# A change to a kernel

A Trainium2 kernel in Tile. Each change is traced through the code before it is run; then its result is given, and at the end why.

## The inputs

From the reference program:

~~~python
kernel_name = 'mk_hybrid_d2_jaxref_r8_9a4760'
~~~

The reference program's inputs, by name, type and shape:

~~~text
L0_attn_a_x: float32 [2, 512, 512]
L0_attn_a_Wq_d: float32 [512, 12]
L0_attn_a_bq_d: float32 [12]
L0_attn_a_W_qk: float32 [12, 128]
L0_attn_a_b_qk: float32 [128]
L0_attn_a_Wkv_d: float32 [512, 4]
L0_attn_a_bkv_d: float32 [4]
L0_attn_a_Wv_u: float32 [4, 512]
L0_attn_a_bv_u: float32 [512]
L0_attn_a_Wo: float32 [512, 512]
L0_attn_a_bo: float32 [512]
L0_attn_b_Wq: float32 [4096, 512]
L0_attn_b_Wkr: float32 [512, 512]
L0_attn_b_Wdk: float32 [512, 512]
L0_attn_b_Wupk: float32 [512, 512]
L0_attn_b_Wupv: float32 [1024, 512]
L0_attn_b_Wo: float32 [512, 4096]
L0_ffn_weight: float32 [512, 512]
L0_ffn_bias: float32 [512]
L0_ffn_lora_A: float32 [3, 16, 512]
L0_ffn_lora_B: float32 [3, 512, 16]
L0_ffn_lora_start_indices: int32 [4]
L1_attn_a_wq_a: float32 [192, 512]
L1_attn_a_q_norm_w: float32 [192]
L1_attn_a_wq_b: float32 [6144, 192]
L1_attn_a_wkv_a: float32 [128, 512]
L1_attn_a_kv_norm_w: float32 [64]
L1_attn_a_wkv_b: float32 [8192, 64]
L1_attn_a_wo: float32 [512, 4096]
L1_attn_b_qkv_w: float32 [512, 1536]
L1_attn_b_qkv_b: float32 [1536]
L1_attn_b_out_w: float32 [512, 512]
L1_attn_b_out_b: float32 [512]
L1_ffn_W_base: float32 [512, 512]
L1_ffn_b_base: float32 [512]
L1_ffn_W_router: float32 [8, 512]
L1_ffn_A: float32 [8, 16, 512]
L1_ffn_B: float32 [8, 512, 16]
~~~

## The kernel

This version passes the check below. Parts that the changes do not touch are left out, as marked.

~~~python
from contextlib import ExitStack
import numpy as np
import concourse.bass as bass
import concourse.tile as tile
from concourse import mybir
from concourse._compat import with_exitstack
from concourse.masks import make_identity
F32 = mybir.dt.float32
F32R = mybir.dt.float32r
I32 = mybir.dt.int32
AF = mybir.ActivationFunctionType
ALU = mybir.AluOpType
AX = mybir.AxisListType
B, S, D = 2, 512, 512
P = 128
NT = S // P
KC = D // P
NTILES = B * NT
H = 32
class Block:
# ... lines 21 to 31 left out
        self.held = None
# ... lines 33 to 66 left out
    def load(self, src, shape, tag, bufs=None, dtype=F32, pool=None):
# ... lines 68 to 110 left out
            self.tc.tile_pool(name="held", bufs=1, space=bass.MemoryType.PSUM)
        )
        self.held = psum.tile([P, 8, 512], F32, tag="held", name="held")
# ... lines 114 to 116 left out
        self.held = None
# ... lines 118 to 120 left out
    def sm(self, width, tag, bufs=None):
# ... lines 122 to 137 left out
    def centred(self, t, bias=None, known=None):
# ... lines 139 to 141 left out
        self.latest = nc.vector.tensor_scalar(
# ... lines 143 to 155 left out
        at = self.PLACE[t % NT] if back else t % NT
# ... lines 157 to 170 left out
    def add_to_x(self, t, ps):
        self.latest = self.nc.vector.tensor_tensor(self.x[t], ps, self.x[t], ALU.add).ins
# ... lines 173 to 177 left out
    def exponents(self, q, keys, probs):
        nc = self.nc
        total = self.sm(NT, "total")
        for qt in range(NT):
# ... lines 182 to 184 left out
            for i in range(4):
                at = self.PLACE[qt] * P + 32 * i
                a, b = (lo + 32 * i, hi) if qt % 2 else (lo, hi - P + 32 * i + 32)
                nc.tensor.matmul(
                    ps[32 * i : 32 * i + 32, a - lo : b - lo],
                    q[:, at : at + 32],
                    keys[:, a:b],
# ... lines 192 to 261 left out
        for r in range(4):
            for i in range(4):
                self.nc.sync.dma_start(
                    out=blocks[32 * i : 32 * i + 32, :, r], in_=v[32 * r : 32 * r + 32]
                )
    @staticmethod
    def run_ordered(n, lead, order, score, maxima, transposed, values, after, opening, extra):
        scores = iter([(u, j, g) for u in range(n) for j in (0, 3, 1, 2) for g in (0, 2, 1, 3)])
        for i in range(lead):
            score(*next(scores))
        for u in range(-1, n):
            left = [(j, g) for j in range(NT) for g in (1, 3, 0, 2)] if u >= 0 else []
            for step in order if u >= 0 else opening:
                if step == "S":
                    at = next(scores, None)
                    if at:
                        score(*at)
                elif step == "X":
                    extra()
                elif step == "T" and left:
                    transposed(u, *left.pop(0))
                elif step == "M" and u + 1 < n:
                    maxima(u + 1)
                elif step == "|" and u > 0:
                    after(u - 1)
            if u >= 0:
                values(u)
        after(n - 1)
    @staticmethod
    def in_order(n, order, do):
        steps = [(s[0], int(s[1]), int(s[2]), int(s[3:])) if s != "|" else s for s in order.split()]
        for p in range(-3, n + 3):
            for step in steps:
                if step == "|":
                    if p > -3:
                        do(p, step)
                elif 0 <= p + step[3] < n:
                    do(p + step[3], *step[:3])
def attn_latent_small(k, a):
    nc, tc = k.nc, k.tc
    with ExitStack() as ctx:
        lp = ctx.enter_context(tc.tile_pool(name="a", bufs=2))
        one = lambda shape, tag, dtype=F32: lp.tile(shape, dtype, tag=tag, name=tag, bufs=1)
        wqd = k.load(a["a_wqd"], [P, KC, P], "w3", 6)
        wkvd = k.load(a["a_wkvd"], [P, KC, P], "w3", 6)
        wqk = k.load(a["a_wqk"], [P, 8, P], "w8", 5)
        bqd = k.load(a["a_bqd"], [P, 1], "a_bqd", 1, pool=lp)
        bkvc = k.load(a["a_bkvc"], [P, 1], "a_bkvc", 1, pool=lp)
        low = k.load(a["c_low"], [P, 4], "c_low", 1, pool=lp)
        k.load_x(1)
        wvT = k.load(a["a_wvT"], [P, KC, 4], "a_wvT", 1, pool=lp)
        own = k.load(a["c_own"], [P, KC, H], "c_own", 1, pool=lp)
        bvu = k.load(a["a_bvu"], [P, KC], "a_bvu", 1, pool=lp)
        wo = k.load(a["a_wo"], [P, KC, D], "w8", 5)
        bo = k.load_row(a["a_bo"], D, "bias")
        HIGH, LOW = 4, 17
        rest = one([P, P], "rest", F32R)
        unit = one([P, P], "unit", F32R)
        nm = [one([P, NT, P], f"nm{i}") for i in range(2)]
        keys = [one([P, S], f"keys{b}", F32R) for b in range(B)]
        qs = [one([P, 8, S], f"qs{b}", F32R) for b in range(B)]
        vals = [one([P, NT, 4, 32], f"vals{b}") for b in range(B)]
        folded = one([P, D], "folded")
        def fills():
            nc.gpsimd.tensor_scalar(rest, k.ident, low[:, 1:2], 1.0, ALU.mult, ALU.mult)
            nc.gpsimd.memset(nm[0], 0.0)
            nc.gpsimd.tensor_copy(unit, k.ident)
            for t in (nm[1], *vals):
                nc.gpsimd.memset(t, 0.0)
        def chained(ps, pairs):
            for i, (lhsT, rhs) in enumerate(pairs):
                nc.tensor.matmul(ps, lhsT, rhs, start=(i == 0), stop=(i == len(pairs) - 1))
                yield 1
        def halved(engine, out, full, at, tag="high"):
            top = lp.tile(list(out.shape), F32R, tag=tag, name="high", bufs=1 if tag != "high" else None)
            engine.tensor_scalar(top, full, low[:, at : at + 1], 1.0, ALU.mult, ALU.mult)
            return engine.tensor_tensor(out, full, top.bitcast(F32), ALU.add).ins
        fulls, cqs = {}, {}
        def latents(b):
            ps = k.turn()
# ... lines 342 to 348 stand in the diff
            full = one([P, S], "full")
            nc.vector.tensor_scalar(full, ps, bqd, 0.5, ALU.add, ALU.mult)
            cqs[b] = one([P, S], "cq", F32R)
            halved(nc.gpsimd if b else nc.vector, cqs[b], full, 2)
        def head(b, t):
            ps = k.turn()
            nc.tensor.matmul(ps, wqks[:, t], cqs[b], start=True, stop=True)
            if (b, t) == (0, 0):
                top = lp.tile([P, S], F32R, tag="high", name="high")
                nc.scalar.copy(top, ps)
                yield 1
                k.correct(ps, rest, top)
# ... lines 361 to 367 stand in the diff
        def latent_values(b):
            tp = k.turn()
            for t in range(NT):
                nc.tensor.transpose(tp[:, bass.ts(t, P)], fulls[b][:, bass.ts(t, P)], k.ident)
            part = tp.rearrange("p (t d) -> p t d", t=NT)[:, :, 0:5]
            for i in range(4):
                to = vals[b][:, :, i, 5 * i : 5 * i + 5]
                k.latest = nc.vector.tensor_copy(to, part).ins
            yield 1
        normal = {}
        def centre(*ts, bias=None):
            for t in ts:
                normal[t] = k.centred(t, bias and bias(), known.pop(t, None))
            yield 0
        def put(t, back=False):
# ... lines 383 to 389 stand in the diff
                wvT.unsqueeze(2).broadcast_to([P, KC, H, 4]),
                ALU.mult,
            )
            yield 0
            ps = k.turn()
            yield from chained(
                ps, [(wv_diag[:, c].rearrange("p h d -> p (h d)"), wo[:, c]) for c in range(KC)]
            )
            nc.scalar.copy(folded, ps)
        added = []
        def fold_bias():
            bv_rep = one([P, KC, P], "wv_diag")
            nc.vector.tensor_copy(bv_rep, bvu.unsqueeze(2).broadcast_to([P, KC, P]))
            yield 0
            ps = k.turn()
            yield from chained(ps, [(bv_rep[:, c], wo[:, c]) for c in range(KC)])
            bias = one([P, D], "bias_all")
            nc.vector.tensor_tensor(bias, ps, bo, ALU.add)
            added.append(bias)
        def add(t):
            with tc.issue_after(k.pooled):
                k.add_bias(t, added[0])
            yield 1
        quartets = [(b, half, i) for b in range(B) for half in range(2) for i in range(4)]
        last = len(quartets) - 1
        qm, probs, raws, ctxs = {}, {}, {}, {}
        rows = [slice(32 * g, 32 * g + 32) for g in range(4)]
        turns = {"S": 0, "T": 0}
        banks = {"S": (0, 1, 2), "T": (3, 4, 5)}
        of_values, other = 6, (7,)
        def own_bank(kind):
            turns[kind] = (turns[kind] + 1) % 3
            return k.held[:, banks[kind][turns[kind]]]
        def score(u, qt, g):
            b, half, i = quartets[u]
            ps = own_bank("S")
            nc.tensor.matmul(
                ps,
                qs[b][rows[g], 4 * half + i, bass.ts(qt, P)],
                keys[b][rows[g]],
                start=True,
                stop=True,
            )
            at = 32 * g + HIGH
            k.latest = nc.vector.tensor_reduce(
                nm[u % 2][:, qt, at : at + 1], ps, AX.X, ALU.max, negate=True
            ).ins
        def split(u):
            every = nm[u % 2].rearrange("p t (g e) -> p t g e", g=4)
            top = lp.tile([P, NT, 4], F32R, tag="top", name="top")
            nc.gpsimd.tensor_copy(top, every[:, :, :, HIGH])
            k.pooled = nc.gpsimd.tensor_tensor(
                every[:, :, :, LOW], every[:, :, :, HIGH], top.bitcast(F32), ALU.subtract
            ).ins
        def maxima(u, apart=False):
            b, half, i = quartets[u]
            tp = k.turn() if apart else own_bank("S")
            for qt in range(NT):
                nc.tensor.transpose(tp[:, bass.ts(qt, P)], nm[u % 2][:, qt], k.ident)
            k.correct(tp, unit, qs[b][:, 4 * half + i])
            t = lp.tile([P, S], F32R, tag="qm", name="qm")
            nc.scalar.copy(t, tp)
            qm[u] = t
        def transposed(u, kc, g):
            b, half, i = quartets[u]
            if (u, kc) not in probs:
                odd = kc % 2
                probs[u, kc] = lp.tile([P, 4, S], F32, tag="pT", name="pt") if odd else k.other()
            ps = own_bank("T")
            nc.tensor.matmul(
                ps, keys[b][rows[g], bass.ts(kc, P)], qm[u][rows[g]], start=True, stop=True
            )
            nc.scalar.activation(probs[u, kc][:, g], ps, AF.Exp)
        def values(u, kc, lo=0, hi=S):
            b, half, i = quartets[u]
            acc = k.held[:, of_values]
            pt = probs[u, kc]
            for g in range(4):
                nc.tensor.matmul(
                    acc[rows[g], lo:hi],
                    vals[b][:, kc, i],
                    pt[:, g, lo:hi],
                    start=(i == 0 and kc == 0),
                    stop=(i == 3 and kc == NT - 1),
                )
            if hi < S:
                return
            probs.pop((u, kc))
            if i == 3 and kc == NT - 1:
                raws[u] = one([P, S], "raw")
                nc.scalar.copy(raws[u], acc)
                extra.extend(following(u))
        def divide(u):
            b, half, i = quartets[u]
            raw = raws.pop(u)
            tp = k.turn()
            for qt in range(NT):
                nc.tensor.transpose(tp[:, bass.ts(qt, P)], raw[:, bass.ts(qt, P)], k.ident)
            part = tp.rearrange("p (n s) -> p n s", s=32)[:, :, 0:20].rearrange(
                "p n (i e) -> p n i e", e=5
            )
            inv = k.sm(64, "inv_all", 2).rearrange("p (t g) -> p t g", t=16)
            nc.vector.reciprocal(inv, part[:, :, :, 4])
            if half == 0:
                ctxs[b] = one([P, 2, 16, 4, 4], "ctx")
            nc.vector.tensor_tensor(
                ctxs[b][:, half],
                part[:, :, :, 0:4],
                inv.unsqueeze(3).broadcast_to([P, 16, 4, 4]),
                ALU.mult,
            )
            yield 1
        def project(u):
            b = quartets[u][0]
            view = ctxs[b].rearrange("p e (t g) i d -> p t e (g i d)", g=4)
            flat = one([P, NT, P], "wv_diag")
            nc.gpsimd.tensor_copy(flat.rearrange("p t (e f) -> p t e f", e=2), view)
            yield 1
            tp = k.turn()
            for t in range(NT):
                nc.tensor.transpose(tp[:, bass.ts(t, P)], flat[:, t], k.ident)
            ctxT = one([P, S], "ctxT")
            nc.scalar.copy(ctxT, tp)
            yield 1
            for t in range(NT):
                ps = k.turn()
                nc.tensor.matmul(ps, ctxT[:, bass.ts(t, P)], folded, start=True, stop=True)
                k.add_to_x(b * NT + t, ps)
                yield 1
        blocks = []
        def begin():
            with tc.issue_after(k.latest):
                blocks.append(AdaptedBlock(k, a))
            yield 0
        def adapt(m):
            for b in range(B):
                fill(2, k.ring[-1])
                blocks[0].adapt(m, b)
                yield 1
        def keep():
            blocks[0].keep()
            yield 0
        def product(t):
            block, ps = blocks[0], k.turn()
            yield from chained(
                ps, [(k.xT[0][:, c, bass.ts(t, P)], block.adapted[0][:, c]) for c in range(KC)]
            )
            k.add_to_x(t, ps)
        def following(u):
            b, half, i = quartets[u]
            if half == 0:
                return [divide(u)]
            if b == 1:
                return [divide(u)] + tail() + [project(u)]
            bias = lambda: blocks[0].bias
            pairs = []
            for t in (0, 2):
                pairs += [centre(t, t + 1, bias=bias), adapt(t), adapt(t + 1), put(t), put(t + 1)]
            return (
                [divide(u), begin(), project(u)]
                + pairs
                + [keep()]
                + [product(0), product(1), centre(0, 1), product(2), product(3)]
                + [put(0, True), put(1, True), centre(2, 3)]
            )
        def tail():
            return [put(2, True), put(3, True)]
        scores = iter(
            [(u, qt, p) for u in range(len(quartets)) for qt in range(NT) for p in range(2)]
        )
        def next_scores():
            at = next(scores, None)
            if at:
                u, qt, p = at
                for g in (2 * p, 2 * p + 1):
                    score(u, qt, g)
                if (qt, p) == (NT - 1, 1):
                    split(u)
        def run(pieces):
            for piece in pieces:
                for _ in piece:
                    pass
        def fill(n, bank):
            for _ in range(n):
                nc.tensor.matmul(k.held[:, bank], unit, keys[0], start=True, stop=True)
        def slices(cost):
            if not extra:
                fill(3, k.ring[-1])
            with tc.issue_after(first):
                while extra and cost > 0:
                    done = next(extra[0], None)
                    if done is None:
                        extra.pop(0)
                    else:
                        cost -= done
        k.ring = k.EVERY
        with tc.manual_schedule(engines={mybir.EngineType.PE, mybir.EngineType.DVE}):
            k.warm(30)
            ahead = [k.statistics(t) for t in range(3)]
            centred = [k.centred(t, known=ahead[t]) for t in range(2)]
            ahead.append(k.statistics(3))
            for t in range(NT):
                if t == 2:
                    centred += [k.centred(i, known=ahead[i]) for i in (2, 3)]
                k.place(t, centred[t], k.turn)
                k.warm(10 if t % 2 else 5)
            with tc.issue_after(k.root):
                fills()
                k.masks()
            k.ring = (3, 4, 5, 7)
            wqks = k.w.tile([P, 8, P], F32R, tag="w8", name="wqks", bufs=5)
            top = k.w.tile([P, 8, P], F32R, tag="w8", name="high", bufs=5)
            nc.vector.tensor_scalar(top, wqk, low[:, 3:4], 1.0, ALU.mult, ALU.mult)
            nc.vector.tensor_tensor(wqks, wqk, top.bitcast(F32), ALU.add)
            known = {t: k.statistics(t) for t in range(NT, NTILES - 1)}
            run([queries(0)])
            known[NTILES - 1] = k.statistics(NTILES - 1)
            run([latents(0)])
            first = k.latest
            for _ in head(0, 0):
                k.warm(5)
# ... lines 611 to 620 stand in the diff
            for n in range(12):
                next_scores()
                slices(1)
                fill(2, of_values)
                if n == 7:
                    with tc.issue_after(k.latest):
                        adapter_coefficients(k, a)
                if n == 8:
                    maxima(0)
            run(extra)
            extra = later
            k.ring = other
            for u in range(len(quartets)):
                if u == last:
# ... lines 635 to 641 stand in the diff
                        moved = True
                    for g in (2, 3) if step % 2 == 0 else (0, 1):
                        transposed(u, step // 2, g)
                    if step == 6 and not light and u < last:
                        maxima(u + 1)
                        moved = True
                    if second:
                        values(*second.pop(), S // 2, S)
                    if step % 2 == 0 and len(behind) > 1:
                        at = behind.pop(0)
                        ends = (quartets[at[0]][2], at[1]) in ((0, 0), (3, NT - 1))
                        if light and step < 6 and not ends:
                            values(*at, 0, S // 2)
                            second.append(at)
                        else:
                            values(*at)
                        if u == last:
                            slices(1)
                    else:
                        slices(2 if u == last else 1)
                    if step % 2:
                        behind.append((u, step // 2))
            k.ring = (0, 1, 2, 3, 4, 5, 7)
            for at in behind:
                values(*at)
            run(extra)
        k.ring = k.EVERY
        return blocks[0]
def adapter_coefficients(k, a):
    nc = k.nc
    k.coef = k.const.tile([P, 1], F32, tag="coef", name="coef")
    starts = k.load_row(a["f0_starts"], 4, "f0_starts", dtype=I32)
    rows = k.load(a["c_lora"], [P, 4], "c_lora", 1)
    startf = k.sm(4, "startf", 1)
    nc.vector.tensor_copy(startf, starts)
    c = k.sm(4, "le", 1)
    nc.vector.tensor_scalar(c, startf, rows[:, 3:4], None, ALU.is_le)
    r = k.sm(3, "rank", 1)
    both = k.sm(2, "adapter", 1)
    nc.vector.tensor_tensor(both, c[:, 1:3], c[:, 2:4], ALU.mult)
    nc.vector.tensor_tensor(r[:, 0:2], c[:, 1:3], both, ALU.subtract)
    nc.vector.tensor_copy(r[:, 2:3], both[:, 1:2])
    nc.vector.tensor_tensor(r, r, rows[:, 0:3], ALU.mult)
    nc.vector.tensor_reduce(k.coef, r, AX.X, ALU.add)
class AdaptedBlock:
    R = 48
    def __init__(self, k, a):
        self.k = k
        self.w = k.load(a["f0_w"], [P, KC, D], "w8", 5)
        self.la = k.load(a["f0_a"], [P, D], "w3", 6)
        self.lb = k.load(a["f0_b"], [P, D], "w3", 6)
        self.bias = k.load_row(a["f0_bias"], D, "bias")
        k.nc.vector.tensor_scalar(self.la, self.la, k.coef, None, ALU.mult)
        self.adapted = self.buffers()
    def buffers(self):
        return [
            self.k.w.tile([P, KC, D], F32, tag="w8", name="adapted", bufs=5) for b in range(B)
        ]
    def keep(self):
        k = self.k
        self.kept = [
            k.dram.tile([P, KC, D], F32, tag=f"kept{b}", name=f"kept{b}") for b in range(B)
        ]
        for b in range(B):
            k.nc.gpsimd.dma_start(out=self.kept[b], in_=self.adapted[b])
    def again(self, bias):
        k = self.k
        self.adapted = self.buffers()
        for b in range(B):
            k.nc.sync.dma_start(out=self.adapted[b], in_=self.kept[b])
        self.bias = k.load_row(bias, D, "bias")
    def adapt(self, m, b):
        k, nc = self.k, self.k.nc
        own = slice(64 * b, 64 * b + self.R)
        ps = k.turn()
        nc.tensor.matmul(ps, self.la[own, bass.ts(m, P)], self.lb[own], start=True, stop=True)
        nc.vector.tensor_tensor(self.adapted[b][:, m], ps, self.w[:, m], ALU.add)
    def product(self, b, t):
        k = self.k
        ps = k.turn()
# ... lines 722 to 746 left out
        self.k, self.sums, self.apart, self.of = k, sums, apart, {}
        self.held = [
            k.w.tile([P, 3, D // 2], F32, tag="w3", name="wo_sum", bufs=6) for i in range(2)
        ]
# ... lines 751 to 768 left out
        self.of[key] = {
            1: pair(b11), 2: pair(b21), 3: pair(b22), 4: pair(t4), 5: pair(t1), 6: t2, 7: pair(t3)
        }
# ... lines 772 to 786 left out
        after = n in (5, 6)
# ... lines 788 to 801 left out
def attn_gqa(k, a, bound, block):
    nc, tc = k.nc, k.tc
    G, J = 8, 4
    with ExitStack() as ctx:
        lp = ctx.enter_context(tc.tile_pool(name="b", bufs=2))
        one = lambda shape, tag: lp.tile(shape, F32, tag=tag, name=tag, bufs=1)
        wdk = k.load(a["b_wdk"], [P, KC, D], "w8", 5)
        tables = {}
        for n in ("cosq", "sinq", "cosk", "sink"):
            tables[n] = one([P, S], n)
# ... lines 812 to 824 left out
        def latents(b, m):
            if m == 0:
                ckvT[b] = one([P, KC, S], "ckvT")
            ps = k.turn()
            k.chain(ps, [(wdk[:, c, bass.ts(m, P)], k.xT[b][:, c]) for c in range(KC)])
            nc.scalar.copy(ckvT[b][:, m], ps)
# ... lines 831 to 837 left out
        keys, vals = {}, {}
        def prepare_keys(m):
# ... lines 840 to 854 left out
            keys[m] = kt
        def prepare_values(m):
# ... lines 857 to 865 left out
            latest[m] = vt
        def spread_values(m):
            vals[m] = lp.tile([P, S // 32, P], F32, tag="vals", name="vals", bufs=1)
            k.spread(latest.pop(m), vals[m])
        latest, qs, ctxs = {}, {}, {}
        turned = one([P, J * k.WIDE], "turned")
        tokens = lambda b, c, n: k.xT[b][:, 2 * c : 2 * c + 2, bass.ts(n, S // 2)]
        heads = lambda m, i, r, c: w[m]["wq"][:, 2 * c : 2 * c + 2, bass.ts(2 * i + r, P)]
        ends = [s.rearrange("p c s -> p (c s)")[:, k.TRIANGLE :] for s in k.spare]
        xs = [one([P, 2, S // 2], f"x_sum{i}") for i in range(3)]
# ... lines 876 to 883 left out
        def weight_sums(m, i):
# ... lines 885 to 887 left out
            a11, a12, a21, a22 = (heads(m, i, r, c) for r in range(2) for c in range(2))
# ... lines 889 to 897 left out
        def queries(m, i, part):
            b = groups[m][1]
            a11, a12, diff, a22, both, less, last = ws[m, i]
            x = lambda c, n: tokens(b, c, n)
            add = lambda out, ps, sb: nc.vector.tensor_tensor(out, ps, sb, ALU.add)
            copies = ends[0][:, :S]
            if part == 0:
                ps = k.turn()
                product(ps[:, first], a11, x(0, 0))
                product(ps[:, second], both, xs[0])
                nc.scalar.copy(copies, ps)
            elif part == 1:
                q0, q1 = qs[m, 2 * i], qs[m, 2 * i + 1] = [
                    lp.tile([P, S], F32, tag="q", name="q", bufs=3) for r in range(2)
                ]
                ps = k.turn()
                product(ps[:, first], less, xs[1])
                product(ps[:, second], diff, xs[2])
                add(q0[:, second], ps[:, first], copies[:, first])
                add(q1[:, first], ps[:, second], q0[:, second])
                for out, of in ((q0[:, second], q0[:, second]), (q1[:, second], q1[:, first])):
                    nc.gpsimd.tensor_tensor(out, of, copies[:, second], ALU.add)
            else:
                pair = q0, q1 = qs[m, 2 * i], qs[m, 2 * i + 1]
                ps = k.turn()
                product(ps[:, first], a12, x(1, 0))
                product(ps[:, second], a22, xs[3])
                add(q0[:, first], ps[:, first], copies[:, first])
                add(q1[:, first], ps[:, second], q1[:, first])
                ps = k.turn()
                product(ps[:, first], last, x(1, 1))
                add(q0[:, second], ps[:, first], q0[:, second])
                for q in pair:
                    t2 = k.work.tile([P, S], F32, tag="xn", name="t2")
                    sin = tables["sinq"]
                    nc.vector.tensor_tensor(t2[0:64], q[64:128], sin[64:128], ALU.mult)
                    nc.vector.tensor_tensor(t2[64:128], q[0:64], sin[0:64], ALU.mult)
                    mul = nc.gpsimd if m else nc.vector
                    mul.tensor_tensor(q, q, tables["cosq"], ALU.mult)
                    k.pooled = nc.gpsimd.tensor_tensor(q, q, t2, ALU.add).ins
        def softmax(m, j):
            probs = k.other().rearrange("p t s -> p (t s)")
            k.normalise(probs, k.exponents(qs.pop((m, j)), keys[m], probs), range(NT))
            return probs
        def values(m):
# ... lines 943 to 945 left out
            c = ctxs[m] = lp.tile([P, J, S], F32, tag="ctxT", name="ctxT", bufs=1)
# ... lines 947 to 967 left out
        def beside(m, j):
# ... lines 969 to 980 left out
            if m == G - 1 and j < 2:
                latents(1, 2 * j)
                latents(1, 2 * j + 1)
# ... lines 984 to 1021 left out
        with tc.manual_schedule(engines={mybir.EngineType.PE}):
# ... lines 1023 to 1025 left out
            def put(pair):
                for t, xn in pair:
                    k.place(t, xn, k.turn)
            pair = centre(0)
            latents(0, 0)
            with tc.issue_after(k.root):
                weight_sums(0, 0)
            latents(0, 1)
            latents(0, 2)
            put(pair)
            pair = centre(1)
            latents(0, 3)
# ... lines 1038 to 1041 left out
            put(pair)
            for part in range(3):
                queries(0, 0, part)
# ... lines 1045 to 1047 left out
            for n in range(len(units) + J):
                m, i = divmod((n + 2) // 2, 2)
                more = m < len(groups)
                if more:
                    queries(m, i, 2 * (n % 2))
                if n < len(units):
                    probs[n] = softmax(*units[n])
                if more and n % 2 == 0:
                    queries(m, i, 1)
# ... lines 1057 to 1063 left out
def attn_mla(k, a):
# ... lines 1065 to 1068 left out
    with ExitStack() as ctx:
        lp = ctx.enter_context(tc.tile_pool(name="m", bufs=2))
        one = lambda shape, tag: lp.tile(shape, F32, tag=tag, name=tag, bufs=1)
        wa = k.load(a["m_wa"], [P, KC, QL + KL + 64], "w8", 5)
        cosq, sinq = one([P, S], "cosq"), one([P, S], "sinq")
# ... lines 1074 to 1088 left out
        lat0 = [one([P, S], f"lat0_{b}") for b in range(B)]
        lat1 = [one([P, S], f"lat1_{b}") for b in range(B)]
        kT = [one([P, S], f"kT{b}") for b in range(B)]
        vals = [one([P, S // 32, KL], f"vals{b}") for b in range(B)]
# ... lines 1093 to 1179 left out
        def fold_values(grp, heads):
            if heads[0] == 0:
                ms[grp] = lp.tile([P, J, D], F32, tag="fold", name="fold", bufs=1)
            for j in heads:
# ... lines 1184 to 1192 left out
        def queries(u):
            grp, b, h = u
            v = ws[grp][h // J]
            j = slice(h % J, h % J + 2)
            cols = lambda t: t.rearrange("p j c -> p (j c)")
            lat, pe = k.turn(), k.turn()
            nc.tensor.matmul(lat, cols(v["lat"][:, j]), lat0[b], start=True, stop=False)
            nc.tensor.matmul(pe, cols(v["pe"][:, j]), lat0[b], start=True, stop=False)
            for ps, half in ((lat, slice(0, 64)), (pe, slice(64, 128))):
                nc.tensor.matmul(
                    ps, cols(v["rest"][half, j]), lat1[b][half], start=False, stop=True
                )
            pes[u] = pe
            for e in range(2):
                q = qs[grp, b, h + e] = lp.tile([P, S], F32, tag="q", name="q", bufs=4)
                nc.scalar.mul(q[0:64], lat[64 * e : 64 * e + 64], scale)
        def rotate(u, add=nc.gpsimd):
# ... lines 1210 to 1215 left out
            def rest():
                add.tensor_tensor(t2, t2, sinq, ALU.mult)
                for e in range(2):
                    half = slice(64 * e, 64 * e + 64)
                    k.pooled = add.tensor_tensor(
                        qs[grp, b, h + e][64:128], t1[half], t2[half], ALU.add
# ... lines 1222 to 1227 left out
        def values(grp, b):
# ... lines 1229 to 1240 left out
            c = ctxs[grp, b] = lp.tile([P, J, S], F32, tag="ctxT", name="ctxT", bufs=1)
# ... lines 1242 to 1254 left out
        def beside(m, h):
# ... lines 1256 to 1261 left out
            if last and h == 0:
                rows.extend(k.centred(t) for t in range(2))
            if last and h == 1:
                for t in range(2):
                    k.place(t, rows[t], k.turn)
                rows.extend(k.centred(t) for t in range(2, NT))
# ... lines 1268 to 1287 left out
        def opening():
# ... lines 1289 to 1313 left out
            queries(units[0])
            rotate(units[0], nc.vector)()
            transposed(1, LAST[0])
            for n in range(E):
                pair = n % 2 == 0
                if pair:
                    queries(units[n + 2])
# ... lines 1321 to 1343 left out
        with tc.manual_schedule(engines=engines):
            for n in range(E, len(units) + E):
                m, h = divmod(n, E)
                pair = n % 2 == 0 and n + 2 < len(units)
                if pair:
                    queries(units[n + 2])
# ... lines 1350 to 1463 left out
        k, bias = self.k, self.bias()
# ... lines 1465 to 1491 left out
        self.k.layernorm(t, self.k.turn, bias=self.added)
# ... lines 1493 to 1515 left out
class CausalBound:
# ... lines 1517 to 1523 left out
        self.row = k.w.tile([P, D], F32, tag="bias", name="bound", bufs=1)
# ... lines 1525 to 1535 left out
    def sum(self):
# ... lines 1537 to 1539 left out
        norm = k.sm(H, f"bound{len(self.norms)}", 1)[:1]
        k.nc.vector.tensor_reduce(
            norm, ps[:1].rearrange("p (h d) -> p h d", h=H), AX.X, ALU.add
# ... lines 1543 to 1555 left out
class HeadRooms:
    SPARE = 16
    def __init__(self, k, a, pool):
        self.k = k
        one = lambda shape, tag: pool.tile(shape, F32, tag=tag, name=tag, bufs=1)
        self.column = k.load(a["c_spare"], [P, 1], "c_spare", 1)
        self.q = one([P, 8, S], "qs")
        self.kk = one([P, 8, S], "ks")
        self.v = one([P, NT * H * 17 + 32], "vs")
        self.nm = [one([P, NT, P], f"nm{i}") for i in range(2)]
# ... lines 1566 to 1572 left out
def attn_mha(k, a, exact, rooms, experts):
# ... lines 1574 to 1578 left out
    with ExitStack() as ctx:
        lp = ctx.enter_context(tc.tile_pool(name="h", bufs=2))
# ... lines 1581 to 1590 left out
        v_of = lambda kc, head: v[:, (kc * H + head) * 17 : (kc * H + head) * 17 + 32]
# ... lines 1592 to 1596 left out
        def rotated(b, i, tt):
# ... lines 1598 to 1609 left out
            if tt % 2:
                half = slice(tt - 1, tt + 1)
                for n in range(8):
                    at = 32 * (n % 4)
                    nc.sync.dma_start(
                        out=every[i][at : at + 16, n // 4, half],
                        in_=fulls[i][16 * n : 16 * n + 16, half],
# ... lines 1617 to 1633 left out
        def values(b, t):
            ps = k.turn()
            k.chain(ps, [(k.xT[b][:, c, bass.ts(t, P)], wv[:, c]) for c in range(KC)])
            nc.vector.tensor_tensor(
                v[:, t * H * 17 : (t + 1) * H * 17].rearrange("p (h d) -> p h d", d=17)[:, :, 0:16],
# ... lines 1639 to 1642 left out
        def core(b, causal):
# ... lines 1644 to 1724 left out
                raws[u] = lp.tile([P, S], F32, tag="raw", name="raw")
# ... lines 1726 to 1747 left out
            ctxT = k.other()
            for c in range(T):
# ... lines 1750 to 1755 left out
                copy(ctxT[:, c], tp)
            for t in range(NT):
                ps = k.turn()
                k.chain(ps, [(ctxT[:, i, bass.ts(t, P)], wo[:, i]) for i in range(T)])
# ... lines 1760 to 1767 left out
def kernel_body(ctx: ExitStack, tc: tile.TileContext, a: dict, out: bass.AP):
# ... lines 1769 to 1776 left out
    with k.tc.tile_pool(name="f1", bufs=2) as own:
        experts = Experts(k, a, own)
        with k.tc.tile_pool(name="heads", bufs=1) as pool:
# ... lines 1780 to 1789 left out
def _constants():
# ... lines 1791 to 1793 left out
    c["c_own"] = (
        np.arange(H)[None, None, :] == (np.arange(KC)[None, :, None] * 8 + p[:, None, None] // 16)
    ).astype(f)
    at = p % 32
# ... lines 1798 to 1820 left out
    at = p % 64 // 32 * 16 + p % 16
# ... lines 1822 to 1833 left out
def _layout(i):
# ... lines 1835 to 1863 left out
    heads = lambda w, n: w.reshape(n, w.shape[0] // n, w.shape[1])
    groups = lambda w: w.transpose(0, 2, 1).reshape(8, KC, P, -1).transpose(0, 2, 1, 3)
    o["b_wdk"] = _kmajor(i["L0_attn_b_Wdk"].T)
    o["b_wq"] = groups(heads(i["L0_attn_b_Wq"], 8))
    wkr, wupk = heads(i["L0_attn_b_Wkr"], 8), heads(i["L0_attn_b_Wupk"], 8)
# ... lines 1869 to 1871 left out
    o["b_wupv"] = groups(heads(i["L0_attn_b_Wupv"], 8))
# ... lines 1873 to 1920 left out
~~~

## The check

Each version is built for the chip and then run in the instruction-level simulator with its race detector on. The run must end, and the outputs must be finite and agree with the reference within bounds. A version can fail by a data race, a semaphore race, a deadlock, NaN or inf, wrong values, a read of memory that it has not written, or a refusal by the build. The simulator fills memory that was never written with NaN and refuses most reads of bytes that still belong to an earlier tile. Tile gives a tile its slot at its first write; tiles of one tag take their slots in the order in which the code first writes them, while other ready work may be reordered; a deadlock over slots is found when the kernel is built.

## Change 1, to the kernel above

~~~diff
--- before.py
+++ after.py
@@ -342,7 +342,7 @@
             yield from chained(ps, [(wkvd[:, c], k.xT[b][:, c]) for c in range(KC)])
             full = fulls[b] = one([P, S], "full")
             nc.vector.tensor_scalar(full, ps, bkvc, None, ALU.add)
-            k.latest = halved(nc.gpsimd if b else nc.vector, keys[b], full, 0, "wv_diag")
+            k.latest = halved(nc.gpsimd if b else nc.vector, keys[b], full, 0, "high" if b else "wv_diag")
         def queries(b):
             ps = k.turn()
             yield from chained(ps, [(wqd[:, c], k.xT[b][:, c]) for c in range(KC)])
@@ -361,7 +361,7 @@
                 nc.scalar.copy(qs[b][:, t], ps)
                 yield 0
                 return
-            full = one([P, S], "wv_diag")
+            full = one([P, S], "ctxT" if t % 2 else "wv_diag")
             nc.scalar.copy(full, ps)
             halved(nc.gpsimd, qs[b][:, t], full, 1)
             yield 1
@@ -383,7 +383,7 @@
             k.place(t, normal.pop(t), k.turn, back)
             yield 1
         def fold():
-            wv_diag = one([P, KC, H, 4], "wv_diag")
+            wv_diag = one([P, KC, H, 4], "ctxT")
             nc.vector.tensor_tensor(
                 wv_diag,
                 own.unsqueeze(3).broadcast_to([P, KC, H, 4]),
@@ -611,10 +611,11 @@
             fill(2, of_values)
         extra = [centre(NT, NT + 1), head(0, 1), head(0, 2), head(0, 3), put(NT), put(NT + 1)]
         extra += [centre(NT + 2, NT + 3), latent_values(0), head(0, 4), put(NT + 2)]
-        extra += [put(NT + 3), head(0, 5), head(0, 6), head(0, 7)]
+        extra += [put(NT + 3)]
+        others = [head(0, t) for t in range(5, 8)]
         heads = [head(1, t) for t in range(8)]
         adds = [add(t) for t in range(NTILES)]
-        later = [queries(1), latents(1), *heads[:4], latent_values(1)]
+        later = [*others, queries(1), latents(1), *heads[:4], latent_values(1)]
         later += [fold_bias(), *heads[4:], fold(), *adds]
         behind, second = [], []
         with tc.manual_schedule(engines={mybir.EngineType.PE}):
@@ -635,7 +636,7 @@
                     k.ring = (0, 1, 2, 7)
                 moved = False
                 for step in range(8):
-                    light = not extra or extra[0] in heads + adds
+                    light = not extra or extra[0] in others + heads + adds
                     next_scores()
                     if step == 7 and not moved and u < last:
                         maxima(u + 1, light)
~~~

### Trace

1. Hunks in order.
 - `latents`: the `top` tile for `keys[1]` moves from tag "wv_diag" to "high"; b=0 stays.
 - `head`: `full` takes tag "ctxT" for odd t, "wv_diag" for even t.
 - `fold`: `wv_diag` [P, KC, H, 4] moves to tag "ctxT".
 - Lists: `head(0, 5..7)` leave `extra` and become `others`, at the front of `later`.
 - `light`: also true while `extra[0]` is in `others`. This affects `maxima`'s bank (7 or 0-2) and the halving of `values` in bank 6.

2. Does the "high" change give a bad slot? `halved` has `bufs=1 if tag != "high" else None`, so b=1 takes the pool's two bufs. `keys[1]` is [P, S], so `top` is 2 KiB per partition, like the other "high" tiles in `lp`. The large `high` tile belongs to `k.w` under tag "w8" and does not share them. `top` is written and read by two consecutive GpSimd instructions. Tile orders the second after the first, and the value is computed as before with column 0 of `low`. Closed.

3. "ctxT" sizes: `full` is 512 fp32, `fold`'s tile is 4*32*4 = 512 fp32, and `project`'s `ctxT` is 512 fp32. All are 2 KiB, and the tag already existed through `project`. There is no growth.

4. Could "ctxT" with one slot form a cycle? The first writes in order are heads (0,1), (0,3), (0,5), (0,7), (1,1), (1,3), (1,5), (1,7), then `fold`, then `project(7)` and `project(15)`. Each head writes `full` on ScalarE and reads it in `halved(nc.gpsimd, ...)` before its `yield 1`, so no reader comes after a later writer. `fold` holds its tile over four chained matmuls, but `slices` only advances `extra[0]` and pops it once exhausted. No other piece can open a "ctxT" tile in between. `following(7)` is appended with `extra.extend`, behind `fold()`. PE's manual order is the same code order, so every wait points backwards. No cycle.

5. "wv_diag" with one slot: `latents(0)`'s `top`, even heads of b=0, heads (1,0) and (1,2), `bv_rep`, heads (1,4) and (1,6), then `flat`. `bv_rep`'s matmuls are all emitted before `heads[4:]` begin. Closed for the same reason as step 4.

6. Do the delayed heads still find their inputs? `cqs[b] = one([P, S], "cq", F32R)` has a single slot, so `queries(1)` takes over `cqs[0]`'s. The suspicion is that `head(0, 7)` reads it afterwards. `later = [*others, queries(1), ...` puts all three reads first, and PE keeps that order, so the slot is released only after head (0,7)'s matmul. `fulls[0]` is read by `latent_values(0)`, still in the first `extra`, before `queries(1)` reuses "full". `wqks` is needed until head (1,7), as before.

7. Are `qs[0][:, 5..7]` written before `score` reads them? There are 8 `next_scores` calls per quartet. The opening 12 emit all of u=0 and half of u=1. In main iteration u, steps 0-3 finish u+1 and steps 4-7 start u+2. Quartet 5 starts at iteration 3 step 4, global step 28. `slices(1)` gives one head per step: (0,5) at step 0, (0,6) at step 1, (0,7) at step 2. `maxima(5)` comes later still. For the opening, u=1 starts at n=8 and head (0,1) was emitted at n=0; quartet 2 starts at main step 4, quartet 4 at main step 20, and heads (0,2), (0,4) are in the first `extra`, completed by `run(extra)`. Closed.

8. The opening loop now has cost 3+2+1+1+1+1 = 9. Iterations 0-8 spend it, n=9 pops the last piece, and n=10 and 11 see `not extra` and run `fill(3, k.ring[-1])` on bank 7 (ring 3, 4, 5, 7). Could this destroy live data? It happens only with no suspended piece, so every bank-7 reader has been emitted already, and Tile orders PE's write after it. `maxima(0)` at n=8 uses an S bank, 0-2. `unit` and `keys[0]` are already written. Nothing is lost.

9. Timetable of `later` in global steps: others 0-2, queries(1) 3-6, latents(1) 7-10, heads (1,0..3) 11-14, latent_values(1) 15, fold_bias 16-19, heads (1,4..7) 20-23, fold 24-27, adds 28-35. Quartet 8's scores start at step 52, quartet 12's at 84. `keys[1]`, `qs[1]` and `vals[1]` are all emitted by then. `following(3)` arrives about step 34 and now queues behind the last adds, so `divide(3)` comes about step 36. `raw` is next written about step 66, after `divide(3)`. `following(7)` also comes about then, after the adds, so `added[0]` and `folded` exist.

10. Can `maxima(u + 1, light)` with `k.turn()` on bank 7 clobber a suspended chain? `light` holds only when `extra[0]` is absent, a head or an add. A head of t>0 yields only after its ScalarE copy is emitted, so its bank is spent. At step 6 the piece is queries(1), `light` is false, and `maxima(1)` takes an S bank. At step 15 `extra[0]` is head (1,3), at 23 head (1,6) left from step 22, at 31 an add: bank 7 is free in each. At step 28 `fold` is suspended with its copy pending; `light` is false and it is not a `maxima` step. Closed.

11. Halved `values` in bank 6: a light even step under 6 pops `at`. During `others` (steps 0-3), `behind` never holds more than one entry at an even step, so nothing is halved. At step 12 `at` = (1, 0): i=1, kc=0, not in `ends`, `start` false in both halves. The Trainium skill's PSUM page says a matmul without `first_mm` adds where the bit is set. The full-width opening matmul set those bits, and `fill(2, of_values)` is over by then. The second half follows at step 13, before step 14 asks for another probability tile; at most two tiles of a kind are live.

12. The test `extra[0] in others + heads + adds` compares generators by identity, and `others` is assigned before use. `other = (7,)` is a different name. GpSimd touches only SBUF in the moved lines; PSUM is read by ScalarE, which is legal.

13. Weighing: slots, operand timing, banks and accumulation flags all close. The riskiest new access is head (0,7) reading `cqs[0]` so late. It is closed by `later = [*others, queries(1), ...`; the score deadline is met 26 steps early. The forecast is a pass, with residual doubt over the unprinted scheduler behaviour.

Verdict before the run: it passes the check (chance of passing: 91 in 100).

### Result

The version deadlocked.

~~~text
DeadlockException: Deadlock detected!
Tile w3_2902 (needed by I-2903, InstDMACopy from kernel.py::69) is waiting for a slot of tag 'w3' (without tag= or offset=, a tile's tag is its name) of pool 'w' (bufs=6); all of that tag's slots are held by w3_1520, w3_1522, w3_2351, w3_2353, w3_2615, w3_2617.
Tile bound_3554 (needed by I-3555, InstDMACopy from kernel.py::1526) is waiting for a slot of tag 'bias' of pool 'w' (bufs=1); all of that tag's slots are held by bias_1524.
Tile raw_1421 (needed by I-1422, InstTensorCopy from kernel.py::480) is waiting for a slot of tag 'raw' (without tag= or offset=, a tile's tag is its name) of pool 'a' (bufs=1); all of that tag's slots are held by raw_982.
If the tiles on a line above must be live at the same time, raise bufs= for their tag or give some of them another tag.
  line 1918, in kernel: with tile.TileContext(nc) as tc:
~~~

## Trying a fix

`raw_1421` is `raws[7]`; its only slot is held by `raw_982`, `raws[3]`, until `divide(3)`. Before `u == last`, an even step with `len(behind) > 1` calls no `slices`. Iteration 0 therefore has six slices and each later one four: 35 before u=8, step 2, where `raws[7]` is written. `*others` raises `later` from 33 to 36 units, so `divide(3)` is the 37th, at u=8, step 5. PE first needs bank 6 for quartet 8 at step 4, behind the raw copy: a cycle. The held w3 and bias tiles are likely consequences. `divide(11)` would be unit 75 of 74 before `raws[15]`, the same slip. Merely moving `divide(3)` forward would leave that. Extra slices in iteration 0 meet both deadlines without another raw buffer.

~~~diff
--- before.py
+++ after.py
@@ -660,5 +660,5 @@
                             slices(1)
                     else:
-                        slices(2 if u == last else 1)
+                        slices(2 if u in (0, last) else 1)
                     if step % 2:
                         behind.append((u, step // 2))
~~~

Iteration 0 now spends 12 units, so `divide(3)`, unit 37, falls at u=7, step 1, before `raws[7]`. The work of `following(7)` then starts at u=8, step 3; its 37 units plus `divide(11)` need 38 of the 39 left. No tile is added, and piece order stays. Two pieces may share a step, but bank 7 waits point backwards in PE order. An effect of unprinted scheduling is the remaining risk, and it looks small. Chance of passing: 90 in 100.

The patched version passed the check.

The pass confirms that the six extra units spent by the same six `slices` calls in iteration 0 cure the deadlock; the patched version was not run on a chip. The whole change is kept, and its delayed heads end sooner. The try's second deadline is untested. It calls `divide(11)` "the same slip", but between `raws[15]` and `divide(11)` PE writes nothing to bank 6, as `k.ring = (0, 1, 2, 3, 4, 5, 7)` before `run(extra)` shows, so no cycle follows from it. Two bufs for "raw" might also do.

## Why change 1 failed

The rule that decides the case is that when the last reader of a single-slot tile runs on an engine kept in code order, it must be emitted before any work on that engine that waits, directly or through other engines, for the tile's next writer. `one([P, S], "raw")` gives the one slot, and the manual schedule keeps PE in code order.

Before the change, `later` cost 33 units, which made `divide(3)` call 34, at u = 7 step 7, ahead of the next raw copy. Nothing but this count protected the slot.

On a chip. The build stops while the instructions are being ordered, so no program exists and nothing reaches a chip.

The trace in hindsight. The forecast was wrong. Step 9 went wrong: it assumed one `slices` call per step and placed `divide(3)` "about step 36". The printed branch `if step % 2 == 0 and len(behind) > 1:` calls `slices(1)` only under `if u == last:`, so from iteration 1 on the queue drains at half that rate. The step's own numbers for `raws[3]` (34) and the next `raw` (66) were right. At the true rate `divide(3)` lands on step 69, past 66. The total of 36 was also right; only the rate was unchecked.

The timetable in step 10 has the same error. Step 11's claim that (1, 0) is halved at step 12 is false as well: after 8 calls `extra[0]` is `latents(1)`, so `light` is false. Steps 4 and 5 tested slot order for "ctxT" and "wv_diag", but "raw" was checked only through that timetable, although its reader sits in the queue that this change lengthened. Step 13's claim that the slots all close is therefore false too.

To carry over. When work is moved into a paced queue, count the actual pacing calls between two writes of each single-slot tile whose reader waits at the end of that queue. Check that the reader is still emitted before any work on its own in-order engine that depends on the next write.
